# A change to a kernel

A Trainium2 kernel in raw Bass. Each change is traced through the code before it is run; then its result is given, and at the end why.

## The inputs

From the reference program:

~~~python
kernel_name = 'mk_seq_preln_d1_jaxref_r8_e30e4d'
~~~

The reference program's inputs, by name, type and shape:

~~~text
L0_attn_resid_stream: float32 [4, 1024, 128]
L0_attn_attn_mask: int32 [2, 256]
L0_attn_W_q: float32 [16, 128, 64]
L0_attn_W_k: float32 [16, 128, 64]
L0_attn_W_v: float32 [16, 128, 64]
L0_attn_W_o: float32 [16, 64, 128]
L0_attn_b_q: float32 [16, 64]
L0_attn_b_k: float32 [16, 64]
L0_attn_b_v: float32 [16, 64]
L0_attn_b_o: float32 [128]
L0_attn_ln_w: float32 [128]
L0_attn_ln_b: float32 [128]
L0_ffn_enc_W: float32 [128, 256]
L0_ffn_enc_b: float32 [256]
L0_ffn_s2c_W: float32 [256, 64]
L0_ffn_s2c_b: float32 [64]
L0_ffn_rW1: float32 [64, 64]
L0_ffn_rb1: float32 [64]
L0_ffn_rW2: float32 [64, 8]
L0_ffn_rb2: float32 [8]
L0_ffn_We1: float32 [8, 64, 128]
L0_ffn_be1: float32 [8, 128]
L0_ffn_We2: float32 [8, 128, 64]
L0_ffn_be2: float32 [8, 64]
L0_ffn_c2s_W: float32 [64, 256]
L0_ffn_c2s_b: float32 [256]
L0_ffn_dec_W: float32 [256, 128]
L0_ffn_dec_b: float32 [128]
L0_ffn_ln_g: float32 [128]
L0_ffn_ln_b: float32 [128]
~~~

## The kernel

This version passes the check below. Parts that the changes do not touch are left out, as marked.

~~~python
from contextlib import ExitStack
import numpy as np
import concourse.bass as bass
from concourse import mybir
F32 = mybir.dt.float32
F32R = mybir.dt.float32r
ACT = mybir.ActivationFunctionType
ALU = mybir.AluOpType
AXIS_X = mybir.AxisListType.X
P = 128
B, S, D = 4, 1024, 128
NH, DH = 16, 64
HP = NH // 2
STEPS = B * HP
QT = S // P
UNITS = 2 * QT
NT = B * S // P
CH = 512
NC = B * S // CH
TC = CH // P
# ... lines 21 to 23 left out
TR = 32
EPS = 1e-5
GSTEPS = 14
DMA = 16
SPREADS = 2
BIG = 3.0e38
RING = 4
def build_program(nc, a, out):
    with ExitStack() as ctx:
        def sb(name, shape, dt=F32):
            return ctx.enter_context(nc.sbuf_tensor(name, shape, dt))
        def sem(name):
            return ctx.enter_context(nc.semaphore(name))
        X = sb("X", [P, NT, D])
# ... lines 38 to 44 left out
        BV = sb("BV", [P, NH * DH])
        BVT = sb("BVT", [P, HP])
        BO = sb("BO", [P, D])
        BQK = sb("BQK", [P, NH])
        BQKS = sb("BQKS", [P, 2])
        QKSCALE = sb("QKSCALE", [P, 1])
        LNW = sb("LNW", [P, 1])
        LNB = sb("LNB", [P, 1])
        EPST = sb("EPST", [P, 1])
        EPS4 = sb("EPS4", [P, 1])
        WQK, XTB = sb("WQK", [P, 2, P]), sb("XTB", [P, S])
        XW = sb("XW", [P, S])
        WF = sb("WF", [P, S + 2 * P], F32R)
        RAW = sb("RAW", [P, 4, CH])
        QS = sb("QS", [P, 2, S], F32R)
        KHP, KLP = (sb(name, [P, 2, 2, S], F32R) for name in ("KHP", "KLP"))
        KH, KL = ([x[:, i] for i in range(2)] for x in (KHP, KLP))
        V = sb("V", [P, QT, P])
        VR = sb("VR", [P, P // TR, QT, P])
        SSB = [sb(f"SSB{i}", [P, S]) for i in range(2)]
        PRS = sb("PRS", [P, 2 * (1 + 2 + 3 + 4) * P])
        PRL = [sb(f"PRL{i}", [P, S]) for i in range(RING)]
# ... lines 67 to 70 left out
        RSB = sb("RSB", [P, 2, CH])
        OT = sb("OT", [P, CH])
        PTZ = sb("PTZ", [P, QT * 9 * P + 2 * CH + P])
        ZN = [PTZ[:, QT * 9 * P + i * CH:QT * 9 * P + (i + 1) * CH] for i in range(2)]
        def exps_of(n):
            w = (n // 2 + 1) * P
            if n >= UNITS // 2:
                return PRL[n % RING][:, 0:w]
# ... lines 79 to 81 left out
        def turned_of(n):
            t, h = n // 2, n % 2
            w = (t + 1) * P
            r = t if h == 0 else QT - 1 - t
            c0 = r * 9 * P + h * (r + 1) * P
            return PTZ[:, c0:c0 + w]
        def turned_block(h, kt, j, rows):
            key = slice(kt * P + j * TR, kt * P + (j + 1) * TR)
            step = (9 + h) * P
            tiles = PTZ[rows, h * P:h * P + QT * step].rearrange("p (r c) -> p r c", c=step)
# ... lines 92 to 102 stand in the diff
        DECW = XW[:, 512:768].rearrange("p (m d) -> p m d", m=HB)
        C2SW = XW[:, 768:1024]
        wv = WV[:, :, :].rearrange("p h e -> p (h e)")
# ... lines 106 to 111 left out
        ENCB, S2CB, RB1 = BV[:, 0:2], BV[:, 2:3], BV[:, 3:4]
        RW2, RB2, BE1 = BV[:, 8:16], BV[:, 16:24], BV[:, 24:32]
        C2SB, BE2 = BV[:, 32:34], BV[:, 64:128]
        WE1 = WF[:, 0:S].rearrange("p (e h) -> p e h", e=E)
        RW1 = WF[:, S:S + P]
        BE2H, BE2L = WF[:, S + P:S + P + M], WF[:, S + P + M:S + 2 * P]
        SPREAD = KL[0][:, 0, :].rearrange("p (e m) -> p e m", e=E)
        GSTACK = KL[0][:, 1, P:P + CH]
        HIGH = KL[0][:, 0, :]
        HIGH1 = KL[0][:, 1, 0:P]
        ONES = BV[:, 128:256]
        FST = BV[:, 256:256 + 6 * NT].rearrange("p (t c) -> p t c", c=6)
        FMV = BV[:, 448:448 + 2 * NT].rearrange("p (t c) -> p t c", c=2)
        FSD, FRS = BV[:, 512:512 + NT], BV[:, 544:544 + NT]
        CH_ = [KH[0][:, i, 0:CH] for i in range(2)]
        CL_ = [KH[0][:, i, CH:S] for i in range(2)]
        tiled = lambda f: f.rearrange("p (t d) -> p t d", d=P)
        YF, YT = tiled(RAW[:, 0, :]), RAW[:, 1, :]
        ET = [RAW[:, 2 + i, :] for i in range(2)]
        C32, T1 = (V[:, i * TC:(i + 1) * TC, :].rearrange("p t d -> p (t d)") for i in range(2))
        GP = tiled(PRS[:, 0:CH])
        small = lambda i, n=TC * E: PRS[:, CH + i:CH + i + n]
# ... lines 134 to 137 left out
        GR, EQ = (PRS[:, 2 * CH + 256 * i:2 * CH + 256 * i + TC * E * E].rearrange("p (t e f) -> p t e f", e=E, f=E) for i in range(2))
        F = [PTZ[:, i * CH:(i + 1) * CH] for i in range(12)]
        H, GH, O, SMT = F[0:2], F[2:6], F[6], F[7:9]
        DT, DD = tiled(F[10]), tiled(F[11])
        NRM, PRO, OUT = tiled(SSB[0][:, 0:CH]), tiled(SSB[0][:, CH:S]), tiled(SSB[1][:, 0:CH])
        ST2, MV2, SD2, RS2 = (sb("ST2", [P, TC, 6]), sb("MV2", [P, TC, 2]), sb("SD2", [P, TC]), sb("RS2", [P, TC]))
        SP_ = [ctx.enter_context(nc.psum_tensor(f"SPS{i}", [P, S], F32)) for i in range(2)]
# ... lines 145 to 151 stand in the diff
        x_loaded = [sem(f"x_loaded{b}") for b in range(B)]
        scale_set = sem("scale_set")
        mask_step = sem("mask_step")
# ... lines 155 to 161 stand in the diff
        x_staged = [sem(f"x_staged{c}") for c in range(2)]
        keys_spread = [sem(f"keys_spread{c}") for c in range(2)]
        qk_filled = sem("qk_filled"); qk_evac = sem("qk_evac")
        v_filled = sem("v_filled"); v_evac = sem("v_evac")
        q_rounded = sem("q_rounded"); k_rounded = sem("k_rounded"); q_split = sem("q_split"); k_split = sem("k_split")
        s_filled = sem("s_filled"); s_masked = sem("s_masked"); exp_done = sem("exp_done")
# ... lines 168 to 171 left out
        bias_filled = sem("bias_filled"); bias_ready = sem("bias_ready")
# ... lines 173 to 201 left out
        NORM_TILES = (slice(0, QT), slice(QT, NT))
# ... lines 203 to 213 left out
        def stage_x(sp, it, c):
            part = bass.ds(((it // HP) % B) * S + c * CH, CH)
            sp.wait_ge(v_filled, it * 2 + c - 1)
            sp.nop(nofuse=True)
            sp.dma_start(XTB[:, c * CH:(c + 1) * CH], xt_dram[:, part]).then_inc(x_staged[c], DMA)
        def stage(sp, it):
            pair = it % HP
            if not (isinstance(it, int) and it == 0):
                sp.wait_ge(qk_evac, it * 4)
                sp.nop(nofuse=True)
            sp.dma_start(WQK[:, :, 0:DH], a["W_q"][bass.ds(pair * 2, 2), :, :].rearrange("h d e -> d h e")).then_inc(staged, DMA)
            sp.dma_start(WQK[:, :, DH:P], a["W_k"][bass.ds(pair * 2, 2), :, :].rearrange("h d e -> d h e")).then_inc(staged, DMA)
            if not (isinstance(it, int) and it == 0):
                sp.dma_start(BQKS[:, :], BQK[:, bass.ds(pair * 2, 2)]).then_inc(staged, DMA)
        def spread(sp, it, par, c):
            part = slice(c * CH, (c + 1) * CH)
            sp.wait_ge(k_split, it * 4 + 2 * c + 2)
            for x in (KH[par], KL[par]):
                sp.dma_start(x[0:DH, :, part].bitcast(F32), x[DH:P, :, part].bitcast(F32)).then_inc(keys_spread[c], DMA)
        def store_v(sp, it, par):
            sp.wait_ge(v_evac, it * 2 + 2)
            sp.dma_start(v_dram[par], V[:, :, :].rearrange("p t c -> p (t c)")).then_inc(v_stored[par], DMA)
        def spread_v(sp, it, half, par, c):
            sp.wait_ge(v_stored[par], (half + 1) * DMA)
            sp.nop(nofuse=True)
            if not (isinstance(it, int) and it == 0):
                sp.wait_ge(pv_done, (it - 1) * QT + (c + 1) * TC)
# ... lines 241 to 244 left out
        def spread_sums(sp, it):
# ... lines 246 to 249 left out
            for h in range(2):
                sp.dma_start(RSB[h * DH:(h + 1) * DH, :, :], rcp_dram[h].rearrange("g r c -> g (r c)").partition_broadcast(DH)).then_inc(r_spread, DMA)
        @block.sync
        def _(sp):
            x_tiles = a["x"].rearrange("b (t p) d -> p (b t) d", p=P)
            def load_x(b):
                sp.dma_start(X[:, b * QT:(b + 1) * QT, :], x_tiles[:, b * QT:(b + 1) * QT, :]).then_inc(x_loaded[b], DMA)
# ... lines 257 to 259 left out
            sp.dma_start(BQK[0:DH, :], a["b_q"].rearrange("h e -> e h"), allow_slow_non_contiguous=True).then_inc(bqk_loaded, DMA)
            sp.dma_start(BQK[DH:P, :], a["b_k"].rearrange("h e -> e h"), allow_slow_non_contiguous=True).then_inc(bqk_loaded, DMA)
# ... lines 262 to 266 left out
            sp.dma_start(WO[:, :, :], a["W_o"].rearrange("(p h) e d -> (h e) p d", h=2)).then_inc(wo_loaded, DMA)
            sp.dma_start(BO[:, :], a["b_o"].partition_broadcast(P)).then_inc(wo_loaded, DMA)
            sp.dma_start(BVT[:, :], a["b_v"].rearrange("(p h) e -> (h e) p", h=2), allow_slow_non_contiguous=True).then_inc(wo_loaded, DMA)
# ... lines 270 to 287 stand in the diff
                    store_v(sp, 0, 0)
                else:
                    spread_sums(sp, it - 1)
                if last:
                    load_ffn()
                else:
                    stage(sp, it + 2)
# ... lines 295 to 311 stand in the diff
                for dst, src in [(WE1_RAW[r], a["We1"].rearrange("e m h -> m e h")) for r in (slice(0, M), slice(M, P))] + \
                        [(W2, a["We2"].rearrange("e h m -> h e m")), (DECW, a["dec_W"].rearrange("(m p) d -> p m d", p=P)),
                         (C2SW[0:M], a["c2s_W"]), (C2SW[M:P], a["c2s_W"]), (ENCW, a["enc_W"]),
# ... lines 315 to 330 left out
            spread_sums(sp, STEPS - 1)
# ... lines 332 to 336 left out
                store(c)
            sp.wait_ge(stored, NC * DMA)
        def split_q(gp, it, s):
# ... lines 340 to 350 stand in the diff
            h, c = s % 2, s // 2
# ... lines 352 to 360 stand in the diff
            gp.wait_ge(out_copied, it * 2 + g + 1)
            xs = X[:, bass.ds((it // HP) * QT + g * TC, TC), :]
            gp.tensor_tensor(xs, xs, OT[:, :].rearrange("p (t d) -> p t d", d=D), ALU.add).then_inc(out_evac, 1)
        @block.gpsimd
        def _(gp):
# ... lines 366 to 370 left out
            gp.affine_select(out=MASK[:, S - P:S], in_=MASK[:, S - P:S], compare_op=ALU.is_ge, fill=BIG,
# ... lines 372 to 374 left out
            gp.wait_ge(lower_set, 1)
            gp.affine_select(out=LOWER[:, :, :], in_=LOWER[:, :, :], compare_op=ALU.is_gt, fill=0.0,
                             base=0, pattern=[[1, E], [-1, E]], channel_multiplier=0).then_inc(lower_set, 1)
# ... lines 378 to 386 stand in the diff
                        gp.wait_ge(s_filled, it * UNITS)
                    for s in range(4):
                        split_k(gp, it + 1, 1 - par, s)
# ... lines 390 to 402 stand in the diff
                if not last:
                    for s in (2, 3):
                        split_q(gp, it + 1, s)
                    gp.wait_ge(q_split, it * 4 + 8)
# ... lines 407 to 412 stand in the diff
                gp.tensor_tensor(YF, X[:, bass.ds(c * TC, TC), :],
                                 FMV[:, bass.ds(c * TC, TC), 0:1].broadcast_to([P, TC, D]), ALU.subtract).then_inc(f_centred, 1)
                gp.wait_ge(f_centred, k + 1)
                gp.tensor_tensor(YF, YF, FRS[:, bass.ds(c * TC, TC)].unsqueeze(2).broadcast_to([P, TC, D]), ALU.mult).then_inc(f_y, 1)
            def finish(c):
                gp.wait_ge(g_y, c + 1)
                gp.tensor_tensor(PRO, NRM, LNG.unsqueeze(1).broadcast_to([P, TC, D]), ALU.mult).then_inc(nrm_free, 1)
                gp.wait_ge(nrm_free, c + 2)
                gp.tensor_tensor(OUT, PRO, LNBB.unsqueeze(1).broadcast_to([P, TC, D]), ALU.add).then_inc(f_shifted, 1)
                gp.wait_ge(f_shifted, c + 1)
                gp.tensor_tensor(OUT, OUT, X[:, bass.ds(c * TC, TC), :], ALU.add).then_inc(f_out, 1)
                gp.wait_ge(stored, (c + 1) * DMA)
            gp.wait_ge(f_weights, 1)
            gp.tensor_tensor(SPREAD[0:2 * LOW], IDENT[0:2 * LOW, 0:E].unsqueeze(2).broadcast_to([2 * LOW, E, P]),
                             IDENT[0:2 * LOW, LOW:LOW + E].unsqueeze(2).broadcast_to([2 * LOW, E, P]), ALU.add).then_inc(f_spread, 1)
# ... lines 428 to 430 left out
            add_out(gp, STEPS - 1, 0)
            add_out(gp, STEPS - 1, 1)
            gp.wait_ge(exp_done, STEPS * UNITS)
# ... lines 434 to 439 left out
                else:
                    finish(c - 1)
            each_chunk(gp, chunk)
# ... lines 443 to 451 stand in the diff
        def side(x, it):
            if isinstance(it, int):
                return x[:, it % 2]
# ... lines 455 to 457 left out
        def pe_qk(pe, it, s, bank):
            h, c = s % 2, s // 2
            pe.matmul(bank, WQK[:, h, :], XTB[:, c * CH:(c + 1) * CH], start=True, stop=True).then_inc(qk_filled, 1)
        def pe_v(pe, it, s, bank):
            for k in range(TC):
                t = s * TC + k
                last = pe.matmul(bank[:, k * P:(k + 1) * P], XTB[:, t * P:(t + 1) * P],
                                 WV[:, bass.ds((it % HP) * 2, 2), :].rearrange("p h e -> p (h e)"), start=True, stop=True)
            last.then_inc(v_filled, 1)
        def pe_scores(pe, it, n):
            t, h = n // 2, n % 2
            w = (t + 1) * P
            q, kh, kl = QS[:, h, t * P:(t + 1) * P], side(KHP, it)[:, h, :], side(KLP, it)[:, h, :]
            for c0 in range(0, w, CH):
                wc = max(min(CH, w - c0), 256)
                pe.matmul(SP_[n % 2][:, c0:c0 + wc], q, kh[:, c0:c0 + wc], start=True, stop=False)
                last = pe.matmul(SP_[n % 2][:, c0:c0 + wc], q, kl[:, c0:c0 + wc], start=False, stop=True)
            last.then_inc(s_filled, 1)
        def pe_values(pe, it, *blocks):
            for kt in blocks:
                if kt == 0:
                    pe.wait_ge(turned, it * UNITS + UNITS)
# ... lines 480 to 482 left out
                for j in range(P // TR):
                    for i in range(P // TR):
                        rows = slice(i * TR, (i + 1) * TR)
                        for h in range(2):
                            last = pe.matmul(ZB[h * DH:(h + 1) * DH, i, kt * TR:QT * TR], VR[rows, j, kt, h * DH:(h + 1) * DH],
                                             turned_block(h, kt, j, rows), start=(kt == 0 and j == 0),
                                             stop=(kt == QT - 1 and j == P // TR - 1))
                last.then_inc(pv_done, 1)
        def pe_out(pe, it, g, bank):
            pe.wait_ge(zn_done, it * 4 + 4)
            for i in range(TC):
                last = pe.matmul(bank[:, i * P:(i + 1) * P], ZN[g][:, i * P:(i + 1) * P],
                                 WO[:, bass.ds(it % HP, 1), :].rearrange("p o d -> p (o d)"), start=True, stop=True)
# ... lines 496 to 502 stand in the diff
        def pe_step(pe, it, first, last):
            def scores(*units):
                for n in units:
                    if n in (0, UNITS // 2):
                        c = n // (UNITS // 2)
                        pe.wait_ge(keys_spread[c], spread_count(it))
                        pe.wait_ge(q_split, it * 4 + 2 * c + 2)
                    wait(pe, s_masked, it * UNITS + n - 1)
                    pe_scores(pe, it, n)
            def qk(s):
                if last:
# ... lines 514 to 532 stand in the diff
            def values(*blocks):
                if first:
                    return
                if blocks[0] == 0:
                    if last:
                        pe.wait_ge(out_copied, it * 2 - 2)
                        pe.wait_ge(v_evac, it * 2 + 2)
                    else:
                        pe.wait_ge(qk_evac, it * 4 + 8)
                pe_values(pe, it - 1, *blocks)
            def out_of(g):
                if not first:
                    pe_out(pe, it - 1, g, TB[g])
# ... lines 546 to 564 stand in the diff
            scores(13)
            values(6, 7)
# ... lines 567 to 605 left out
        def pe_hidden(pe, c, par, e):
            wait(pe, f_relu, c * E + e - 1)
            pe.matmul(TB[e % 2][:, :], WE1[:, e, :], CH_[par], start=True, stop=False)
            pe.matmul(TB[e % 2][:, :], WE1[:, e, :], CL_[par], start=False, stop=True).then_inc(f_h, 1)
# ... lines 610 to 614 left out
        def pe_experts(pe, c, p):
# ... lines 616 to 618 left out
            for e in (2 * p, 2 * p + 1):
                last = pe.matmul(Z[(e % 2) * M:(e % 2 + 1) * M, :], W2[:, e, :], GH[e % 4], start=(p == 0), stop=(e == E - 1))
            if p == E // 2 - 1:
                for be2 in (BE2H, BE2L):
                    last = pe.matmul(Z[0:M, :], be2[0:2 * LOW], GSTACK[0:2 * LOW], start=False, stop=be2 is BE2L)
            last.then_inc(f_w2, 1)
        def pe_c2s(pe, c, m, bank=MB):
            if m == 0:
                pe.wait_ge(f_o, c + 1)
            elif bank is MB:
                pe.wait_ge(f_smt, c * 2 + 1)
            pe.matmul(bank[:, :], C2SW[:, m * P:(m + 1) * P], O, start=True, stop=True).then_inc(f_c2s, 1)
        def pe_decode(pe, c):
            pe.wait_ge(f_smt, c * 2 + 2)
            for k in range(TC):
                for m in range(HB):
                    last = pe.matmul(MB[:, k * P:(k + 1) * P], SMT[m][:, k * P:(k + 1) * P], DECW[:, m, :], start=(m == 0), stop=(m == HB - 1))
            last.then_inc(f_dec, 1)
        @block.tensor
        def _(pe):
            pe.wait_ge(pool_const, 1)
            turn_norm(pe, 0)
# ... lines 641 to 657 stand in the diff
            pe_step(pe, STEPS - 1, False, True)
            it = STEPS - 1
            pe.wait_ge(s_masked, STEPS * UNITS)
            pe.wait_ge(f_weights, 7)
            pe.matmul(GB[0][:, 0:D], ONES, DECW[:, 0, :], start=True, stop=False)
            pe.matmul(GB[0][:, 0:D], ONES, DECW[:, 1, :], start=False, stop=True)
            pe.matmul(GB[0][:, D:D + 8], S2CW[:, 0, :], ONES[:, 0:8], start=True, stop=False)
            pe.matmul(GB[0][:, D:D + 8], S2CW[:, 1, :], ONES[:, 0:8], start=False, stop=True).then_inc(f_sums, 1)
            pe_norm_turn(pe, 0)
            pe.wait_ge(out_copied, STEPS * 2 - 2)
# ... lines 668 to 676 left out
            pe_out(pe, it, 0, Z)
            pe_out(pe, it, 1, MB)
            pe.wait_ge(f_biases, 2)
            def chunk(c, par, first, last):
# ... lines 681 to 687 left out
                if first:
                    pe.wait_ge(f_spread, 1)
                    pe.wait_ge(out_copied, STEPS * 2)
# ... lines 691 to 720 left out
            each_chunk(pe, chunk)
            pe_c2s(pe, NC - 1, 0)
# ... lines 723 to 731 stand in the diff
            v.transpose(turned_of(n), exps_of(n)).then_inc(turned, 1)
        def dve_reciprocal(v, it, par):
            v.wait_ge(exp_done, it * UNITS + UNITS)
            sums = RCP[:, :, :].rearrange("p g (t s) -> p g t s", t=TC)[:, :, :, 0:2]
            v.reciprocal(sums, L[:, par * UNITS:(par + 1) * UNITS].rearrange("p (g t h) -> p g t h", g=2, h=2)).then_inc(rcp_done, 1)
            v.wait_ge(rcp_done, it + 2)
            v.transpose(RT[:, :, :].rearrange("p g c -> p (g c)"), RCP[:, :, :].rearrange("p g c -> p (g c)")).then_inc(rcp_turned, 1)
        def dve_zn(v, it, k):
            g, banks = k % 2, slice(2 - k // 2 * 2, 4 - k // 2 * 2)
            v.wait_ge(pv_done, it * QT + QT)
            v.wait_ge(r_spread, it * (2 * DMA) + 2 * DMA)
            v.nop(nofuse=True)
            v.tensor_tensor(ZN[g].rearrange("p (t i r) -> p i t r", i=P // TR, r=TR)[:, banks],
                            ZB[:, banks, g * P:(g + 1) * P].rearrange("p i (t r) -> p i t r", r=TR),
                            RSB[:, g, :].rearrange("p (i t r) -> p i t r", t=TC, r=TR)[:, banks], ALU.mult).then_inc(zn_done, 1)
        def dve_bias(v):
            v.wait_ge(bias_filled, 1)
            v.tensor_tensor(BO[:, :], BO[:, :], TB[0][:, 0:D], ALU.add).then_inc(bias_ready, 1)
        def dve_prepare(v, n):
            if n == 0:
                v.wait_ge(f_high, 2)
                v.tensor_tensor(WF[M:P, 0:S], XTB[M:P, :], HIGH[M:P].bitcast(F32), ALU.subtract).then_inc(f_weights, 1)
            if n == 1:
                v.wait_ge(f_high, 4)
                v.tensor_tensor(RW1[M:P], RW1_RAW[M:P], HIGH1[M:P].bitcast(F32), ALU.subtract).then_inc(f_weights, 1)
                v.tensor_copy(BE2H[0:2 * LOW], BE2[0:2 * LOW]).then_inc(f_high, 1)
                v.wait_ge(f_high, 5)
                v.tensor_tensor(BE2L[0:2 * LOW], BE2[0:2 * LOW], BE2H[0:2 * LOW].bitcast(F32), ALU.subtract).then_inc(f_weights, 1)
                for w in (ENCB, C2SB, S2CW, DECW):
                    v.tensor_scalar(w, w, 0.5, None, ALU.mult).then_inc(f_weights, 1)
        def dve_biases(v):
            v.wait_ge(f_sums, 1)
            v.tensor_tensor(DECB, DECB, GB[0][:, 0:D], ALU.add).then_inc(f_biases, 1)
            v.tensor_tensor(S2CB, S2CB, GB[0][:, D:D + 1], ALU.add).then_inc(f_biases, 1)
        def f_norm_stats(v, tiles):
            for t in tiles:
                v.bn_stats(FST[:, t, :], X[:, t, :]).then_inc(f_stats, 1)
            for t in tiles:
                v.wait_ge(f_stats, t + 1)
                v.bn_aggr(FMV[:, t, :], FST[:, t, :]).then_inc(f_aggr, 1)
        def f_norm_scale(v, i):
            v.wait_ge(f_sd, i + 1)
            v.reciprocal(FRS[:, FNORM[i]], FSD[:, FNORM[i]]).then_inc(f_rs, 1)
        def dve_mask(v, it, par, n):
            w = (n // 2 + 1) * P
            v.wait_ge(s_filled, it * UNITS + n + 1)
            wait(v, exp_done, it * UNITS + n - 1)
# ... lines 779 to 784 stand in the diff
            def turn(*units):
                for n in units:
# ... lines 787 to 790 left out
            def stats(n):
                if last:
                    if n == 1:
                        v.wait_ge(out_evac, (STEPS - HP) * 2 + 1)
# ... lines 795 to 797 left out
                    dve_reciprocal(v, it - 1, 1 - par)
            def zn(k):
# ... lines 800 to 816 stand in the diff
            stats(2)
            turn(0, 1)
            stats(3)
            mask(7)
            mask(8)
            turn(2, 3)
            stats(4)
            mask(9)
            mask(10)
            turn(4, 5)
            stats(5)
            mask(11)
            turn(6, 7)
            mask(12)
# ... lines 831 to 850 left out
        def gates_1(v, c):
            v.wait_ge(f_lg, c + 1)
            s = c * GSTEPS
            v.tensor_tensor(LG, per(A1[:, 0:TC * E]), RB2.unsqueeze(1).broadcast_to([P, TC, E]), ALU.add).then_inc(gate_step, 1)
# ... lines 855 to 857 left out
            v.tensor_tensor(LM, LG, MX.unsqueeze(2).broadcast_to([P, TC, E]), ALU.subtract).then_inc(gate_step, 1)
        def gates_2(v, c, beside):
# ... lines 860 to 863 left out
            def step(op, n):
                op.then_inc(gate_step, 1)
                if n in beside:
                    beside[n]()
                v.wait_ge(gate_step, s + n)
# ... lines 869 to 881 left out
            v.tensor_tensor(twice(GP), G1.unsqueeze(2).broadcast_to([P, TC, 2, E]),
                            RG.unsqueeze(2).unsqueeze(3).broadcast_to([P, TC, 2, E]), ALU.mult).then_inc(f_gates, 1)
        def dve_gates_low(v, c):
            low = slice(LOW, 2 * LOW)
            v.wait_ge(f_ghigh, c + 1)
            v.tensor_tensor(GSTACK[low], GB[0][low], GSTACK[low].bitcast(F32), ALU.subtract).then_inc(f_glow, 1)
        def dve_low(v, c, par):
            v.wait_ge(f_c32, c * 2 + 2)
            v.tensor_tensor(CL_[par], C32, CH_[par].bitcast(F32), ALU.subtract).then_inc(f_cl, 1)
        def dve_gate(v, c, e):
# ... lines 892 to 894 left out
            v.tensor_tensor(GH[e % 4], H[e % 2], GB[e % 2], ALU.mult).then_inc(f_gh, 1)
        def dve_decoded(v, c):
            v.wait_ge(f_dec, c + 1)
            v.tensor_tensor(DD, tiled(MB[:, :]), DECB.unsqueeze(1).broadcast_to([P, TC, D]), ALU.add).then_inc(f_d, 1)
        def dve_out_stats(v, c):
            v.wait_ge(f_dt, c + 1)
            for k in range(TC):
                v.bn_stats(ST2[:, k, :], DT[:, k, :]).then_inc(g_stats, 1)
            for k in range(TC):
                v.wait_ge(g_stats, c * TC + k + 1)
                v.nop(nofuse=True)
                v.bn_aggr(MV2[:, k, :], ST2[:, k, :]).then_inc(g_aggr, 1)
        def dve_out_norm(v, c):
            v.wait_ge(g_sd, c + 1)
            v.reciprocal(RS2[:, :], SD2[:, :]).then_inc(g_rs, 1)
            v.wait_ge(g_rs, c + 1)
            v.wait_ge(nrm_free, c + 1)
            for k in range(TC):
                last = v.tensor_scalar(NRM[:, k, :], DT[:, k, :], MV2[:, k, 0:1], RS2[:, k:k + 1], ALU.subtract, ALU.mult)
            last.then_inc(g_y, 1)
        @block.vector
        def _(v):
            v.memset(QKSCALE[0:DH, :], -(DH ** -0.5)).then_inc(scale_set, 1)
            v.memset(QKSCALE[DH:P, :], 1.0).then_inc(scale_set, 1)
# ... lines 919 to 962 stand in the diff
                dve_turn(v, it, n)
            dve_reciprocal(v, it, 1)
# ... lines 965 to 971 left out
            def chunk(c, par, first, last):
# ... lines 973 to 981 left out
                if first:
                    v.wait_ge(out_evac, STEPS * 2 + 1)
# ... lines 984 to 1000 left out
        def norm_out(act, b):
            for r in range(2):
                act.wait_ge(xt_turned, 2 * b + r + 1)
                act.activation(XST[b][:, r * CH:(r + 1) * CH], NB[b][r], ACT.Identity,
                               bias=LNB[:, 0:1], scale=LNW[:, 0:1]).then_inc(xt_ready, 1)
        def act_qk(act, it, s, bias, bank):
            h, c = s % 2, s // 2
            act.wait_ge(qk_filled, it * 4 + s + 1)
            if not (isinstance(it, int) and it == 0):
                act.wait_ge(q_split, (it - 1) * 4 + s + 1)
                act.wait_ge(k_split, (it - 1) * 4 + s + 1)
                act.nop(nofuse=True)
            act.activation(RAW[:, s, :], bank, ACT.Identity, bias=bias[:, h:h + 1], scale=QKSCALE[:, 0:1]).then_inc(qk_evac, 1)
        def weight_halves(act, r):
            act.wait_ge(f_loaded, FFN_LOADS * DMA)
            raw, high, stack = ((XTB[:, :], HIGH, WF[:, 0:S]), (RW1_RAW, HIGH1, RW1))[r // 2]
            if r % 2 == 0:
                act.activation(high, raw, ACT.Copy).then_inc(f_high, 1)
            else:
                act.activation(stack[0:M], raw[0:M], ACT.Copy).then_inc(f_high, 1)
        def f_deviations(act, i):
            act.wait_ge(f_aggr, FNORM[i].stop)
            act.activation(FSD[:, FNORM[i]], FMV[:, FNORM[i], 1], ACT.Sqrt, bias=EPST[:, 0:1]).then_inc(f_sd, 1)
        def act_exp(act, it, par, n):
            w = (n // 2 + 1) * P
            col = par * UNITS + n
            act.wait_ge(s_masked, it * UNITS + n + 1)
            wait(act, turned, it * UNITS + (n + 1 - RING if n >= UNITS // 2 + RING else n + 1 + RING - UNITS if n >= UNITS // 2 else n + 1 - UNITS))
            act.activation(exps_of(n), SSB[n % 2][:, 0:w], ACT.Exp, bias=NM[:, col:col + 1], scale=-1.0,
                           accum_out=L[:, col:col + 1]).then_inc(exp_done, 1)
        def act_v(act, it, s, bank):
            act.wait_ge(v_filled, it * 2 + s + 1)
            act.activation(V[:, s * TC:(s + 1) * TC, :], bank.rearrange("p (t d) -> p t d", d=P), ACT.Copy).then_inc(v_evac, 1)
# ... lines 1034 to 1037 left out
        def act_step(act, it, half, par, first, last):
            def exps_to(n0, n1):
                for n in range(n0, n1):
                    act_exp(act, it, par, n)
            def qk(s):
                if not last:
                    act_qk(act, it + 1, s, BQKS, ZB[:, (s + 2) % 4, :])
            def out_of(g):
                if not first:
                    act_out(act, it - 1, g, TB[g])
            def v_of(s):
                if not last:
                    if s == 0:
                        act.wait_ge(v_stored[par], (half + 1) * DMA)
                    act_v(act, it + 1, s, ZB[:, 2 + s, :])
# ... lines 1053 to 1069 stand in the diff
            v_of(0)
            if last:
                weight_halves(act, 3)
            exps_to(13, 14)
# ... lines 1074 to 1077 left out
            exps_to(14, 15)
            out_of(1)
            exps_to(15, 16)
        @block.scalar
        def _(act):
            act.wait_ge(scale_set, 4)
            act.activation(NSD2[:, 0:1], EPST[:, 0:1], ACT.Sqrt).then_inc(ln_sd, 1)
            def norm_deviations(i, t):
                act.wait_ge(ln_aggr, t.stop)
                act.activation(NSD[:, t], NMV[:, t, 1], ACT.Sqrt, bias=EPST[:, 0:1]).then_inc(ln_sd, 1)
                act.wait_ge(ln_step, i * 5 + 3)
                act.activation(NSD2[:, t], NVAR[:, t], ACT.Sqrt, bias=EPST[:, 0:1]).then_inc(ln_sd, 1)
            norm_deviations(0, NORM_TILES[0])
            act.wait_ge(ln_loaded, 2 * DMA)
# ... lines 1092 to 1108 stand in the diff
            def turn_of(k):
                act.wait_ge(f_turned, k + 1)
                act.activation(YT, A0, ACT.Copy).then_inc(f_yt, 1)
            def encoded(c):
                for m, bank in ((0, A1), (1, A0)):
                    act.wait_ge(f_enc, c * 2 + m + 1)
                    act.activation(ET[m], bank, ACT.Tanh, bias=ENCB[:, m:m + 1], scale=0.5).then_inc(f_et, 1)
            def cont(c, par):
                act.wait_ge(f_s2c, c + 1)
                wait(act, f_cl, c)
                act.activation(C32, A1, ACT.Identity, bias=S2CB).then_inc(f_c32, 1)
                act.activation(CH_[par], A1, ACT.Identity, bias=S2CB).then_inc(f_c32, 1)
            def routed(c):
                act.wait_ge(f_r1, c + 1)
                act.activation(T1, A0, ACT.Tanh, bias=RB1).then_inc(f_t1, 1)
# ... lines 1124 to 1129 left out
            def hidden(c, e):
                act.wait_ge(f_h, c * E + e + 1)
                wait(act, f_gh, c * E + e - 1)
                act.activation(H[e % 2], TB[e % 2][:, :], ACT.Relu, bias=BE1[:, e:e + 1]).then_inc(f_relu, 1)
            def experts(c):
                act.wait_ge(f_w2, c * 4 + 4)
                act.activation(O, Z[:, :], ACT.Copy).then_inc(f_o, 1)
            def out_hidden(c, m, bank=MB):
                act.wait_ge(f_c2s, c * 2 + m + 1)
                act.activation(SMT[m], bank[:, :], ACT.Tanh, bias=C2SB[:, m:m + 1], scale=0.5).then_inc(f_smt, 1)
            def decoded(c):
                act.wait_ge(f_d, c + 1)
                act.activation(DT, DD, ACT.Tanh, scale=0.5).then_inc(f_dt, 1)
            def out_deviation(c):
                act.wait_ge(g_aggr, (c + 1) * TC)
                act.activation(SD2[:, :], MV2[:, :, 1], ACT.Sqrt, bias=EPS4[:, 0:1]).then_inc(g_sd, 1)
# ... lines 1146 to 1212 left out
~~~

## The check

Each version is built for the chip and then run in the instruction-level simulator with its race detector on. The run must end, and the outputs must be finite and agree with the reference within bounds. A version can fail by a data race, a semaphore race, a deadlock, NaN or inf, wrong values, a read of memory that it has not written, or a refusal by the build. The simulator fills memory that was never written with NaN and refuses most reads of bytes that still belong to an earlier tile.

## Change 1, to the kernel above

~~~diff
--- before.py
+++ after.py
@@ -92,11 +92,11 @@
             if h == 0:
                 return tiles[:, kt:QT, key]
             return tiles[:, 0:QT - kt, key][:, ::-1, :]
-        NST = PRL[3][:, 0:6 * NT].rearrange("p (t c) -> p t c", c=6)
-        NMV = PRL[3][:, 6 * NT:8 * NT].rearrange("p (t c) -> p t c", c=2)
-        NSD, NRS, NVAR, NSD2, NRS2, NSCALE = (PRL[3][:, (8 + i) * NT:(9 + i) * NT] for i in range(6))
-        NY = [t[:, :].rearrange("p (t d) -> p t d", d=D) for t in (SSB[0], SSB[1], SSB[0], PRL[2])]
-        XST = [XTB[:, :]] + [PTZ[:, i * S:(i + 1) * S] for i in range(B - 1)]
+        NST = BV[:, 0:6 * NT].rearrange("p (t c) -> p t c", c=6)
+        NMV = BV[:, 6 * NT:8 * NT].rearrange("p (t c) -> p t c", c=2)
+        NSD, NRS, NVAR, NSD2, NRS2, NSCALE = (BV[:, (8 + i) * NT:(9 + i) * NT] for i in range(6))
+        NY = [t.rearrange("p (t d) -> p t d", d=D) for t in (SSB[0][:, :], XW[:, :], PRL[3][:, :], RSB[:, :, :].rearrange("p g c -> p (g c)"))]
+        XST = [XTB[:, :], turned_of(UNITS - 2), turned_of(UNITS - 1), PTZ[:, QT * 9 * P:QT * 9 * P + 2 * CH]]
         LOWER = sb("LOWER", [P, E, E])
         WE1_RAW = XTB[:, :].rearrange("p (e h) -> p e h", e=E)
         W2 = XW[:, 0:E * M].rearrange("p (e m) -> p e m", e=E)
@@ -145,7 +145,8 @@
         ZB = ctx.enter_context(nc.psum_tensor("ZB", [P, P // TR, CH], F32))
         TB, Z, MB = [ZB[:, 0, :], ZB[:, 1, :]], ZB[:, 2, :], ZB[:, 3, :]
         NB = [(SP_[0][:, 0:CH], SP_[0][:, CH:S]), (SP_[1][:, 0:CH], SP_[1][:, CH:S])]
-        NB += [NB[0], (TB[0], TB[1])]
+        NB = [NB[0], (TB[0], TB[1]), (Z, MB), (TB[0], TB[1])]
+        QKB = [MB, Z, SP_[1][:, 0:CH], SP_[1][:, CH:S]]
         GB = [SP_[0][:, 0:CH], SP_[0][:, CH:S]]
         A0, A1 = SP_[1][:, 0:CH], SP_[1][:, CH:S]
         wv_loaded = sem("wv_loaded"); wo_loaded = sem("wo_loaded"); bqk_loaded = sem("bqk_loaded")
@@ -155,7 +156,7 @@
         pool_const = sem("pool_const")
         ln_loaded = sem("ln_loaded")
         ln_stats = sem("ln_stats"); ln_aggr = sem("ln_aggr"); ln_sd = sem("ln_sd"); ln_step = sem("ln_step")
-        ln_y = sem("ln_y")
+        ln_y = sem("ln_y"); ln_centred = sem("ln_centred"); ln_y3 = sem("ln_y3")
         xt_turned = sem("xt_turned"); xt_ready = sem("xt_ready"); bo_added = sem("bo_added")
         xt_stored = [sem(f"xt_stored{b}") for b in range(B)]
         staged = sem("staged")
@@ -270,18 +271,11 @@
             def store_xt(b):
                 sp.wait_ge(xt_ready, 2 * b + 2)
                 sp.dma_start(xt_dram[:, b * S:(b + 1) * S], XST[b]).then_inc(xt_stored[b], DMA)
-            store_xt(0)
-            sp.wait_ge(xt_stored[0], DMA)
+            spread(sp, 0, 0, 0)
             sp.wait_ge(pool_const, 3)
             stage(sp, 1)
-            for c in range(2):
-                spread(sp, 0, 0, c)
-            for c in range(2):
-                stage_x(sp, 1, c)
-            for b in range(1, B):
-                store_xt(b)
-            for b in range(1, B):
-                sp.wait_ge(xt_stored[b], DMA)
+            spread(sp, 0, 0, 1)
+            store_xt(0)
             def body(it, half, par, first, last):
                 nhalf = half + 1 if par else half
                 if first:
@@ -295,17 +289,24 @@
                     spread(sp, it + 1, 1 - par, 0)
                     spread(sp, it + 1, 1 - par, 1)
                 spread_v(sp, it, half, par, 0)
+                if first:
+                    for b in range(1, B):
+                        store_xt(b)
+                    sp.wait_ge(xt_stored[0], DMA)
                 if not last:
                     stage_x(sp, it + 2, 0)
                     stage_x(sp, it + 2, 1)
                 spread_v(sp, it, half, par, 1)
                 if not last:
                     store_v(sp, it + 1, 1 - par)
+                if first:
+                    for b in range(1, B):
+                        sp.wait_ge(xt_stored[b], DMA)
             def load_ffn():
                 sp.wait_ge(v_filled, STEPS * 2)
                 sp.wait_ge(staged, staged_count(STEPS))
                 for c in range(2):
-                    sp.wait_ge(x_staged[c], STEPS * DMA)
+                    sp.wait_ge(x_staged[c], (STEPS - 1) * DMA)
                 sp.wait_ge(zeroed, 1)
                 col = lambda x: x.rearrange("(o p) -> p o", o=1)
                 n = 0
@@ -340,11 +341,11 @@
             h, c = s % 2, s // 2
             part = slice(c * CH, (c + 1) * CH)
             q, high = RAW[0:DH, s, :], QS[0:DH, h, part]
+            gp.wait_ge(qk_evac, it * 4 + s + 1)
             if not (isinstance(it, int) and it == 0):
-                gp.wait_ge(qk_evac, it * 4 + s + 1)
                 gp.wait_ge(s_filled, (it - 1) * UNITS + UNITS // 2 + c * (UNITS // 2))
-                gp.nop(nofuse=True)
-                gp.tensor_copy(high, q).then_inc(q_rounded, 1)
+            gp.nop(nofuse=True)
+            gp.tensor_copy(high, q).then_inc(q_rounded, 1)
             gp.wait_ge(q_rounded, it * 4 + s + 1)
             gp.tensor_tensor(QS[DH:P, h, part], q, high.bitcast(F32), ALU.subtract).then_inc(q_split, 1)
         def split_k(gp, it, par, s):
@@ -352,9 +353,8 @@
             part = slice(c * CH, (c + 1) * CH)
             k, high = RAW[DH:P, s, :], KH[par][DH:P, h, part]
             gp.wait_ge(qk_evac, it * 4 + s + 1)
-            if not (isinstance(it, int) and it == 0):
-                gp.nop(nofuse=True)
-                gp.tensor_copy(high, k).then_inc(k_rounded, 1)
+            gp.nop(nofuse=True)
+            gp.tensor_copy(high, k).then_inc(k_rounded, 1)
             gp.wait_ge(k_rounded, it * 4 + s + 1)
             gp.tensor_tensor(KL[par][DH:P, h, part], k, high.bitcast(F32), ALU.subtract).then_inc(k_split, 1)
         def add_out(gp, it, g):
@@ -378,9 +378,21 @@
             gp.wait_ge(bqk_loaded, 2 * DMA)
             gp.wait_ge(scale_set, 4)
             gp.tensor_scalar(BQK[:, :], BQK[:, :], QKSCALE[:, 0:1], None, ALU.mult).then_inc(pool_const, 1)
-            for s in range(4):
+            for s in (0, 1):
+                split_q(gp, 0, s)
+            gp.wait_ge(k_split, 2)
+            for s in (2, 3):
                 split_k(gp, 0, 0, s)
+            for s in (2, 3):
                 split_q(gp, 0, s)
+            gp.wait_ge(q_split, 4)
+            gp.wait_ge(x_loaded[B - 1], DMA)
+            gp.wait_ge(ln_step, 10)
+            t = slice((B - 1) * QT, B * QT)
+            gp.tensor_tensor(NY[B - 1], X[:, t, :], NMV[:, t, 0:1].broadcast_to([P, QT, D]), ALU.subtract).then_inc(ln_centred, 1)
+            gp.wait_ge(ln_centred, 1)
+            gp.tensor_tensor(NY[B - 1], NY[B - 1], NSCALE[:, t].unsqueeze(2).broadcast_to([P, QT, D]), ALU.mult).then_inc(ln_y3, 1)
+            gp.wait_ge(ln_y3, 1)
             def body(it, half, par, first, last):
                 if not last:
                     if not first:
@@ -390,13 +402,6 @@
                     for s in (0, 1):
                         split_q(gp, it + 1, s)
                     gp.wait_ge(q_split, it * 4 + 6)
-                if first:
-                    gp.wait_ge(bias_ready, 1)
-                    for b in range(B):
-                        gp.wait_ge(ln_y, 2 * b + 2)
-                        gp.tensor_tensor(X[:, b * QT:(b + 1) * QT, :], X[:, b * QT:(b + 1) * QT, :],
-                                         BO[:, :].unsqueeze(1).broadcast_to([P, QT, D]), ALU.add).then_inc(bo_added, 1)
-                    gp.wait_ge(bo_added, B)
                 if not first:
                     add_out(gp, it - 1, 0)
                     gp.wait_ge(out_evac, it * 2)
@@ -407,6 +412,16 @@
                 if not first:
                     add_out(gp, it - 1, 1)
                     gp.wait_ge(out_evac, it * 2 + 1)
+                if first:
+                    gp.wait_ge(bias_ready, 1)
+                    for b in range(B):
+                        if b < B - 1:
+                            gp.wait_ge(ln_y, 2 * b + 2)
+                        else:
+                            gp.wait_ge(ln_y3, 1)
+                        gp.tensor_tensor(X[:, b * QT:(b + 1) * QT, :], X[:, b * QT:(b + 1) * QT, :],
+                                         BO[:, :].unsqueeze(1).broadcast_to([P, QT, D]), ALU.add).then_inc(bo_added, 1)
+                    gp.wait_ge(bo_added, B)
             each_step(gp, body)
             def norm_in(c, k):
                 wait(gp, f_turned, k)
@@ -443,9 +458,10 @@
             finish(NC - 1)
         def turn_norm(pe, b):
             for r in range(2):
-                pe.wait_ge(ln_y, 2 * b + r + 1)
-                if b == 2:
-                    pe.wait_ge(xt_ready, r + 1)
+                if b < B - 1:
+                    pe.wait_ge(ln_y, 2 * b + r + 1)
+                else:
+                    pe.wait_ge(ln_y3, 1)
                 for k in range(TC):
                     last = pe.transpose(NB[b][r][:, k * P:(k + 1) * P], NY[b][:, r * TC + k, :], IDENT[:, :])
                 last.then_inc(xt_turned, 1)
@@ -496,7 +512,7 @@
             last.then_inc(out_filled, 1)
         def pe_bias(pe):
             pe.wait_ge(wo_loaded, 3 * DMA)
-            pe.wait_ge(qk_evac, 8)
+            pe.wait_ge(xt_ready, 2 * B)
             for p in range(HP):
                 last = pe.matmul(TB[0][:, 0:D], BVT[:, p:p + 1].broadcast_to([P, P]), WO[:, p, :], start=(p == 0), stop=(p == HP - 1))
             last.then_inc(bias_filled, 1)
@@ -514,19 +530,21 @@
                     return
                 if s == 0:
                     pe.wait_ge(staged, staged_count(it + 1))
-                    pe.wait_ge(x_staged[0], (it + 1) * DMA)
+                    if not first:
+                        pe.wait_ge(x_staged[0], it * DMA)
                     pe.wait_ge(v_evac, it * 2 + 2)
                 if s == 2:
-                    pe.wait_ge(x_staged[1], (it + 1) * DMA)
+                    if not first:
+                        pe.wait_ge(x_staged[1], it * DMA)
                     wait(pe, out_copied, it * 2 - 2)
                     if first:
-                        pe.wait_ge(xt_ready, 2 * B)
+                        pe.wait_ge(v_evac, 2)
                 pe_qk(pe, it + 1, s, ZB[:, (s + 2) % 4, :])
             def v_of(s):
                 if last:
                     return
                 if first:
-                    pe.wait_ge(qk_evac, 8)
+                    pe.wait_ge(xt_ready, 6)
                 else:
                     pe.wait_ge(zn_done, it * 4 - 2)
                 pe_v(pe, it + 1, s, ZB[:, 2 + s, :])
@@ -546,19 +564,24 @@
             scores(0)
             qk(0)
             qk(1)
-            if first:
-                pe.wait_ge(v_evac, 2)
-                turn_norm(pe, B - 1)
             qk(2)
             scores(1)
             qk(3)
             scores(2, 3, 4)
             values(0)
             scores(5, 6)
+            if first:
+                pe.wait_ge(qk_evac, 8)
+                turn_norm(pe, 1)
             values(1)
             scores(7, 8)
+            if first:
+                turn_norm(pe, 2)
             values(2)
             scores(9, 10)
+            if first:
+                pe.wait_ge(xt_ready, 4)
+                turn_norm(pe, 3)
             values(3)
             scores(11, 12)
             values(4, 5)
@@ -641,17 +664,11 @@
             pe.wait_ge(staged, staged_count(0))
             for s in range(4):
                 pe.wait_ge(xt_ready, 1 + s // 2)
-                if s >= 2:
-                    pe.wait_ge(k_rounded, s - 1)
-                pe_qk(pe, 0, s, (MB, Z)[s % 2])
-            turn_norm(pe, 1)
-            turn_norm(pe, 2)
+                pe_qk(pe, 0, s, QKB[s])
             pe.wait_ge(wv_loaded, DMA)
             pe_v(pe, 0, 0, TB[0])
             pe_v(pe, 0, 1, TB[1])
             pe.wait_ge(qk_evac, 4)
-            pe.wait_ge(k_rounded, 4)
-            pe.wait_ge(xt_ready, 2 * B - 2)
             pe_step(pe, 0, True, False)
             with pe.Fori(0, STEPS - 2) as j:
                 pe_step(pe, j + 1, False, False)
@@ -723,9 +740,6 @@
             pe_c2s(pe, NC - 1, 1, A0)
             pe_decode(pe, NC - 1)
         def dve_turn(v, it, n, after=False):
-            if isinstance(it, int) and it == 0 and n == 0:
-                for b in range(1, B):
-                    v.wait_ge(xt_stored[b], DMA)
             v.wait_ge(exp_done, it * UNITS + n + 1)
             if n % 2 == 0 and after:
                 v.wait_ge(pv_done, (it - 1) * QT + n // 2 + 1)
@@ -779,6 +793,30 @@
             v.nop(nofuse=True)
             v.tensor_tensor_reduce(out=SSB[n % 2][:, 0:w], in0=SP_[n % 2][:, 0:w], in1=MASK[:, S - w:S], scale=1.0, scalar=BIG,
                                    op0=ALU.add, op1=ALU.min, accum_out=NM[:, par * UNITS + n:par * UNITS + n + 1]).then_inc(s_masked, 1)
+        def norm_stats(v, b):
+            v.wait_ge(x_loaded[b], DMA)
+            for k in range(b * QT, (b + 1) * QT):
+                v.bn_stats(NST[:, k, :], X[:, k, :]).then_inc(ln_stats, 1)
+            for k in range(b * QT, (b + 1) * QT):
+                v.wait_ge(ln_stats, k + 1)
+                v.bn_aggr(NMV[:, k, :], NST[:, k, :]).then_inc(ln_aggr, 1)
+        def norm_scale(v, i, t):
+            def step(op, n):
+                op.then_inc(ln_step, 1)
+                v.wait_ge(ln_step, i * 5 + n)
+            v.wait_ge(ln_sd, 2 * i + 2)
+            step(v.reciprocal(NRS[:, t], NSD[:, t]), 1)
+            step(v.tensor_tensor(NVAR[:, t], NMV[:, t, 1], NRS[:, t], ALU.mult), 2)
+            v.tensor_tensor(NVAR[:, t], NVAR[:, t], NRS[:, t], ALU.mult).then_inc(ln_step, 1)
+            v.wait_ge(ln_sd, 2 * i + 3)
+            step(v.reciprocal(NRS2[:, t], NSD2[:, t]), 4)
+            step(v.tensor_tensor(NSCALE[:, t], NRS[:, t], NRS2[:, t], ALU.mult), 5)
+        def norm_apply(v, b):
+            for k in range(QT):
+                t = b * QT + k
+                op = v.tensor_scalar(NY[b][:, k, :], X[:, t, :], NMV[:, t, 0:1], NSCALE[:, t:t + 1], ALU.subtract, ALU.mult)
+                if k % TC == TC - 1:
+                    op.then_inc(ln_y, 1)
         def dve_step(v, it, half, par, first, last):
             def mask(n):
                 dve_mask(v, it, par, n)
@@ -800,17 +838,24 @@
                 if not first:
                     dve_zn(v, it - 1, k)
             mask(0)
+            if first:
+                mask(1)
+                norm_scale(v, 1, NORM_TILES[1])
+                norm_apply(v, 1)
             if last:
                 v.memset(BV[:, 0:P], 0.0).then_inc(zeroed, 1)
                 v.memset(ONES, 1.0).then_inc(zeroed, 1)
             turn_back(13)
             turn_back(14)
-            mask(1)
+            if not first:
+                mask(1)
             mask(2)
             turn_back(15)
             back()
             mask(3)
             mask(4)
+            if first:
+                norm_apply(v, 2)
             stats(1)
             mask(5)
             mask(6)
@@ -919,44 +964,24 @@
             v.memset(EPST[:, :], EPS).then_inc(scale_set, 1)
             v.memset(EPS4[:, :], 4 * EPS).then_inc(scale_set, 1)
             v.memset(RCP[:, :, :], 1.0).then_inc(rcp_done, 1)
-            def norm_stats(b):
-                v.wait_ge(x_loaded[b], DMA)
-                for k in range(b * QT, (b + 1) * QT):
-                    v.bn_stats(NST[:, k, :], X[:, k, :]).then_inc(ln_stats, 1)
-                for k in range(b * QT, (b + 1) * QT):
-                    v.wait_ge(ln_stats, k + 1)
-                    v.bn_aggr(NMV[:, k, :], NST[:, k, :]).then_inc(ln_aggr, 1)
-            def norm_scale(i, t):
-                def step(op, n):
-                    op.then_inc(ln_step, 1)
-                    v.wait_ge(ln_step, i * 5 + n)
-                v.wait_ge(ln_sd, 2 * i + 2)
-                step(v.reciprocal(NRS[:, t], NSD[:, t]), 1)
-                step(v.tensor_tensor(NVAR[:, t], NMV[:, t, 1], NRS[:, t], ALU.mult), 2)
-                v.tensor_tensor(NVAR[:, t], NVAR[:, t], NRS[:, t], ALU.mult).then_inc(ln_step, 1)
-                v.wait_ge(ln_sd, 2 * i + 3)
-                step(v.reciprocal(NRS2[:, t], NSD2[:, t]), 4)
-                step(v.tensor_tensor(NSCALE[:, t], NRS[:, t], NRS2[:, t], ALU.mult), 5)
-            def norm_apply(b):
-                if b == 2:
-                    v.wait_ge(xt_turned, 2)
-                for k in range(QT):
-                    t = b * QT + k
-                    op = v.tensor_scalar(NY[b][:, k, :], X[:, t, :], NMV[:, t, 0:1], NSCALE[:, t:t + 1], ALU.subtract, ALU.mult)
-                    if k % TC == TC - 1:
-                        op.then_inc(ln_y, 1)
-            norm_stats(0)
-            norm_scale(0, NORM_TILES[0])
-            norm_apply(0)
-            for b in range(1, B):
-                norm_stats(b)
-            norm_scale(1, NORM_TILES[1])
-            norm_apply(1)
-            norm_apply(2)
-            norm_apply(3)
+            norm_stats(v, 0)
+            norm_scale(v, 0, NORM_TILES[0])
+            norm_apply(v, 0)
+            norm_stats(v, 1)
+            for s in range(2):
+                k, high = RAW[DH:P, s, :], KH[0][DH:P, s, 0:CH]
+                v.wait_ge(qk_evac, s + 1)
+                v.tensor_copy(high, k).then_inc(k_rounded, 1)
+                v.wait_ge(k_rounded, s + 1)
+                v.tensor_tensor(KL[0][DH:P, s, 0:CH], k, high.bitcast(F32), ALU.subtract).then_inc(k_split, 1)
+            norm_stats(v, 2)
+            norm_stats(v, 3)
             v.wait_ge(pool_const, 2)
             def body(it, half, par, first, last):
                 dve_step(v, it, half, par, first, last)
+                if first:
+                    for b in range(1, B):
+                        v.wait_ge(xt_stored[b], DMA)
             each_step(v, body)
             it = STEPS - 1
             for n in range(UNITS - 3, UNITS):
@@ -1053,17 +1078,22 @@
             qk(0)
             exps_to(0, 1)
             qk(1)
-            if first:
-                norm_out(act, B - 1)
             qk(2)
             qk(3)
-            exps_to(1, 9)
+            exps_to(1, 7)
+            if first:
+                norm_out(act, 1)
+            exps_to(7, 9)
+            if first:
+                norm_out(act, 2)
             if last:
                 weight_halves(act, 0)
             exps_to(9, 10)
             if last:
                 weight_halves(act, 1)
             exps_to(10, 11)
+            if first:
+                norm_out(act, 3)
             if last:
                 weight_halves(act, 2)
             exps_to(11, 13)
@@ -1092,17 +1122,10 @@
             norm_out(act, 0)
             act.wait_ge(pool_const, 3)
             for s in range(4):
-                act_qk(act, 0, s, BQK, (MB, Z)[s % 2])
-                part = slice(s // 2 * CH, (s // 2 + 1) * CH)
-                for rows, x, rounded in ((slice(0, DH), QS, q_rounded), (slice(DH, P), KH[0], k_rounded)):
-                    act.activation(x[rows, s % 2, part], (MB, Z)[s % 2][rows, :], ACT.Identity,
-                                   bias=BQK[rows, s % 2:s % 2 + 1], scale=QKSCALE[rows, 0:1]).then_inc(rounded, 1)
-                if s == 1:
-                    norm_deviations(1, NORM_TILES[1])
-            norm_out(act, 1)
-            norm_out(act, 2)
+                act_qk(act, 0, s, BQK, QKB[s])
             act_v(act, 0, 0, TB[0])
             act_v(act, 0, 1, TB[1])
+            norm_deviations(1, NORM_TILES[1])
             def body(it, half, par, first, last):
                 act_step(act, it, half, par, first, last)
             each_step(act, body)
~~~

### Trace

1. The diff, in order.
- Statistics move from `PRL[3]` to `BV[:, 0:448]`. `NY` becomes SSB0, XW, PRL[3], RSB. `XST` becomes XTB, `turned_of(14)`, `turned_of(15)` and the PTZ tail.
- `NB` is reassigned: batch 0 in SP_[0], 1 in TB, 2 in Z/MB, 3 in TB. `QKB` is new.
- Semaphores `ln_centred` and `ln_y3` are new.
- SP: `store_xt` is reordered, `stage_x(sp, 1, c)` is gone, and the x_staged counts drop by one.
- Splits for step 0 now round on GpSimd, with keys s=0,1 on DVE.
- GpSimd makes NY[3]. The output-bias add on X moves to the end of its body.
- PE: `turn_norm` 1 and 2 move into step 0, `turn_norm` 3 moves later in it, and the waits of `pe_bias`, `qk` and `v_of` change.
- DVE: the `norm_*` functions move out of the vector block, with `norm_scale(v, 1, ...)` and `norm_apply` 1 and 2 inside step 0. The xt_stored wait moves from `dve_turn(0)` to the end of the first body.
- ACT: `norm_out` 1, 2, 3 come after exps 6, 8, 10. `norm_deviations(1)` follows `act_v`.

2. Shapes. NST is BV 0:192, NMV 192:256 and the six vectors 256:448, inside BV's 1024 columns. Printed BV writes come in the last step (`memset(BV[:, 0:P])`) or in the FFN part. `turned_of(14)`: t=7, h=0, r=7, columns 8064:9088. `turned_of(15)`: r=0, columns 128:1152. The tail is 9216:10240. All are 1024 wide and disjoint. RSB flattens to 1024 columns. The operands are legal: GpSimd touches X, BV, RSB, RAW, QS and KH, all in SBUF.

3. Does a step-0 turn overwrite XST[1] or XST[2] early? Turns 0 and 1 write 0:128 and 9088:9216. Turn 12 writes 6912:7808, turn 13 writes 1408:2304. Only turns 14 and 15 overlap, and `turn_back(14)` and `turn_back(15)` belong to step 1. DVE passes `v.wait_ge(xt_stored[b], DMA)` for b=1..3 after step 0. ZN, at 9216:10240, is also first written by step 1's `dve_zn`. Closed by that wait.

4. Startup banks. `turn_norm(0)` fills SP_[0], and norm_out(0) raises xt_ready to 2. qk s=0..3 go to MB, Z and the two banks of SP_[1], all fresh. v goes to TB0 and TB1. `pe.wait_ge(qk_evac, 4)` frees Z, MB and SP_[1] before step 0. `scores(0)` rewrites SP_[0] after xt_ready 2, waited at s=2. No bank has two users.

5. Key split by two engines. DVE waits qk_evac s+1, raises k_rounded to 1 and 2 and k_split to 1 and 2. GpSimd executes `gp.wait_ge(k_split, 2)` before its own `split_k` for s=2,3. Can DVE's wait on k_rounded 2 be met by GpSimd? GpSimd's first increment needs k_split 2, which follows that wait. SP waits k_split 2 and then 4; ACT's RAW reuse waits s+1. Each value has one possible source. DVE's inputs both start at partition 64, so no quadrant mismatch arises. q_split is from GpSimd alone, and the rounding copy precedes its subtraction through q_rounded.

6. Does ACT's `norm_deviations(1)` deadlock with DVE? It waits ln_aggr 32 (DVE, before step 0) and raises ln_sd to 4, then waits ln_step 8. DVE reaches ln_step 8 after mask(0) and mask(1). mask(1) needs s_filled 2 and exp_done 0. PE reaches scores(1) after qk(0), qk(1), qk(2), which need staged_count(1), v_evac 2 and nothing from ACT's later work: qk banks Z, MB, TB0 are free. SP's stage(1) needs qk_evac 4 and pool_const 3, both earlier, and the key spreads need k_split 4 from GpSimd, whose splits precede its ln_step 10 wait. ACT then raises ln_sd 5 and DVE reaches ln_step 10. No cycle.

7. Batch 1. DVE writes XW, ln_y 3 and 4. PE, after scores(6), waits qk_evac 8, so ACT has read TB from qk(2), qk(3). norm_out(1) after exp 6 waits xt_turned 3, 4. exp 6 needs scores(6), which is ahead of turn_norm(1), and mask(6), which does not wait for turn_norm(1). xt_ready becomes 4.

8. Batch 2. norm_apply(2) writes PRL[3] after mask(4). PE transposes after scores(8) into Z and MB, free by qk_evac 8. ACT reads after exp 8, with xt_turned 6. exp 11 is the first to write PRL[3] (11 % 4 = 3), and it follows norm_out(2) on ACT. The reuse is ordered.

9. Batch 3. GpSimd waits x_loaded[3] and ln_step 10, subtracts into RSB, waits ln_centred 1, multiplies, raises ln_y3. PE waits xt_ready 4 so TB is evacuated, and ln_y3. norm_out(3) follows exp 10, giving xt_ready 8. Can spread_sums(0) overwrite RSB early? Its sums come from dve_reciprocal, after exp_done 16, so after norm_out(3) saw xt_turned 8. SP's wait lines there are left out, but the reciprocal chain must precede its data.

10. Bank reuse afterwards. `pe_bias` writes TB0 after xt_ready 8. `v_of` writes Z and MB after xt_ready 6. Printed PE lines place no bias before turn_norm(3), and DVE's printed sequence through mask(12) holds no dve_bias, so neither blocks the producer of xt_ready 8.

11. XTB without stage_x(1). Steps 0 and 1 both have it//HP = 0, so XTB still holds batch 0. stage_x(2) waits v_filled 3 and 4, and `xt_stored[0]` protects the store. Step it≥1 waits x_staged it*DMA: at it=1, 16, from stage_x(2); at it=30, 480. stage_x runs for 31 bodies, so load_ffn's 31*16 is exact. Batch 1's first read from DRAM is at it=8, after SP's xt_stored waits.

12. SP order in step 0. stage(2) waits qk_evac 8, spread(1) waits k_split 6 and 8 from GpSimd after ln_y3, then the stores wait xt_ready 4, 6, 8. PE and ACT in step 0 need only store_v(0), issued earlier, so SP's blocking harms nobody. DVE's end-of-body wait for xt_stored is met because the stores precede anything needing step 1.

13. Moved output-bias add. Batches 0..2 wait ln_y 2, 4, 6, which is the total from three norm_apply calls, and batch 3 waits ln_y3. The add finishes before step 1's add_out on the same queue behind bo_added 4. Addition order does not change the meaning.

14. The riskiest new accesses are XST[1] and XST[2] inside the turned buffers, closed by DVE's xt_stored waits, and PRL[3] as NY[2], closed by ACT order behind xt_turned 6. The ln_step / ln_sd exchange inside step 0 also runs through. The left-out lines keep some doubt, but the printed lines forecast a pass.

Verdict before the run: it passes the check (chance of passing: 82 in 100).

### Result

The version failed with a semaphore race.

~~~text
SemaphoreRace: SP (I-91) increments semaphore 129:keys_spread1 from 32 to 48 and is not ordered after PE (I-947)'s wait for it >= 32, which can be met by SP (I-76) (incremented it to 16), SP (I-77) (incremented it to 32) and also by SP (I-77) (incremented it to 32) and this update: on hardware the wait may pass after either.
~~~

## Trying a fix

PE waits for `keys_spread[1]` at 32 before unit 8 of step 0. I-76 and I-77, from `spread(sp, 0, 0, 1)`, bring 16 and 32; I-91 opens step 1's chunk-1 spread in body 0. I-91 follows k_split 8, hence qk(3), but PE issues qk(3) before unit 8. Before the change, qk(2) waited for x_staged[1] at 16, a DMA queued behind the spread, and SP also waited on later stores. The change dropped `stage_x(sp, 1, c)`, guarded that wait with `if not first:` and moved the store waits behind I-91. A repair must order I-91 after both counted increments. A wait on SP does so directly; chunk 0 needs none, since PE waits for it before qk(0). From step 1 on, the x_staged wait stands again.

~~~diff
--- before.py
+++ after.py
@@ -277,4 +277,5 @@
             spread(sp, 0, 0, 1)
             store_xt(0)
+            sp.wait_ge(keys_spread[1], 2 * DMA)
             def body(it, half, par, first, last):
                 nhalf = half + 1 if par else half
~~~

SP now sees all 32 counts of I-76 and I-77 before it can issue I-91, so I-91 is ordered after the increments that PE's wait counted. Both DMAs are already issued and need nothing later, so the wait cannot deadlock. Later rounds keep the order of the old version through x_staged. The remaining risk is a second fault in the moved normalisation or in left-out lines that this one hid. Chance of passing: 77 in 100.

The patched version passed the check.

The run confirms that SP's wait for 32 removes the reported race; the patched version was not run on a chip. The patch cures the fault: I-91 is issued only after both chunk 1 copies of step 0 have signalled. SP holds its first body until then. The try said that a repair must order I-91 after both counted increments; ordering it after PE's wait would have done as well. From step 1 on, the order still rests on `x_staged` and queue order; a wait on `keys_spread[1]` ahead of the next c=1 `spread` would state that order directly.

## Why change 1 failed

The rule for a wait for at least a count is that a later increment must be ordered after the wait, or after the increments that the wait counted. In step 0 the change left neither. Before it, the `x_staged[1]` wait in `qk(2)` and SP's own waits for `xt_stored[1]` to `xt_stored[3]` were on DMAs queued behind the spreads, and likely the checker took such a completion as proof that the copies were done. The Trainium skill's DMA page does not grant that in general: completion is not first-in, first-out per issuing engine.

A chip could be harmed by the failing version: the DMA page says that when two DMAs in flight share one semaphore, the later one's early engine completions can fill the count before the earlier one has fully landed, so PE could read key rows that have not landed. The failing version was not run on a chip.

The trace in hindsight. No step tested `keys_spread`. Step 12 considered only blocking: "SP's blocking harms nobody". It named `k_split` 6 and 8 but did not ask whether PE's unit 8 wait comes before the increments they release. Step 11 recounted `x_staged` correctly, but treated the removed step 0 wait only as protection of XTB's contents; the removal also dropped a link from SP's queue to PE after the spreads. Step 14 placed the risk in `XST` and `PRL[3]` and wrongly forecast a pass. Step 2's list of what GpSimd touches leaves out `KL[0]`, which `split_k` writes; it is in SBUF too, so this had no effect on the result.

The printed order in `pe_step` showed the gap: `qk(3)` stands before `scores(2, 3, 4)`, while the c=1 wait comes at unit 8 in `scores(7, 8)`. Step 5 asked which increments can meet a wait on `k_rounded` and `k_split`; the same question for `keys_spread[1]` would have met the fault. The patched version answers it on SP, by waiting for the counted increments themselves.

To carry over. When a first iteration loses a wait on a DMA because its data is no longer needed, check which other DMA waits it helped order, and whether the next increments of those semaphores can start before each wait has passed or its counted increments have landed.
